# A change to a kernel

A Trainium2 kernel in Tile for eight cores. Each change is traced through the code before it is run; then its result is given, and at the end why.

## The inputs

From the reference program:

~~~python
kernel_name = 'mk_flamingo_gated_d1_seqx_r4_5b9086'
~~~

The reference program's inputs, by name, type and shape, before any split over the cores:

~~~text
x: bfloat16 [4, 512, 256]
ctx_1024: bfloat16 [4, 512, 256]
g_xattn: bfloat16 [1]
g_ffn: bfloat16 [1]
L0_xattn_Wq: bfloat16 [256, 256]
L0_xattn_bq: bfloat16 [256]
L0_xattn_Wk: bfloat16 [256, 256]
L0_xattn_bk: bfloat16 [256]
L0_xattn_Wv: bfloat16 [256, 256]
L0_xattn_bv: bfloat16 [256]
L0_xattn_Wo: bfloat16 [256, 256]
L0_xattn_bo: bfloat16 [256]
L0_ffn_q_node_w: bfloat16 [15, 256]
L0_ffn_q_node_b: bfloat16 [15]
L0_ffn_q_w1: bfloat16 [16, 256, 64]
L0_ffn_q_b1: bfloat16 [16, 64]
L0_ffn_q_w2: bfloat16 [16, 64, 256]
L0_ffn_q_b2: bfloat16 [16, 256]
L0_ffn_k_node_w: bfloat16 [15, 256]
L0_ffn_k_node_b: bfloat16 [15]
L0_ffn_k_w1: bfloat16 [16, 256, 64]
L0_ffn_k_b1: bfloat16 [16, 64]
L0_ffn_k_w2: bfloat16 [16, 64, 256]
L0_ffn_k_b2: bfloat16 [16, 256]
L0_ffn_v_node_w: bfloat16 [15, 256]
L0_ffn_v_node_b: bfloat16 [15]
L0_ffn_v_w1: bfloat16 [16, 256, 64]
L0_ffn_v_b1: bfloat16 [16, 64]
L0_ffn_v_w2: bfloat16 [16, 64, 256]
L0_ffn_v_b2: bfloat16 [16, 256]
~~~

## The kernel

This version passes the check below.

~~~python
from contextlib import ExitStack
import ml_dtypes
import numpy as np
import concourse.bass as bass
from concourse import mybir
from concourse.kernels.custom_comms.operand import DstId, get_peer_info, remote_transfer
from concourse.libnrt import PhysicalAddress, logical_to_physical_core_id
F32 = mybir.dt.float32
F16 = mybir.dt.float16
BF = mybir.dt.bfloat16
ACT = mybir.ActivationFunctionType
ALU = mybir.AluOpType
AX = mybir.AxisListType
BIG = 2.0**100
SHIFT = -16 * float(np.log(2.0))
NODE_POS = {"k": 0, "v": 32, "q": 64}
def input_shard_spec():
    b = ("core_a", "core_b")
    return {"x": (b, None, None), "ctx_1024": (b, None, None)}
def _tree_matrix():
    rows = np.zeros((16, 16), np.float32)
    for leaf in range(16):
        node = leaf + 15
        rights = 0
        while node > 0:
            parent = (node - 1) // 2
            right = node == 2 * parent + 2
            rows[parent, leaf] = 1.0 if right else -1.0
            rights += int(right)
            node = parent
        rows[15, leaf] = -rights
    return rows
def kernel(tc, ins, outs):
    nc = tc.nc
    out = outs[0]
    PE, V, S, G, SP = nc.tensor, nc.vector, nc.scalar, nc.gpsimd, nc.sync
    tree = _tree_matrix()
    bf = ml_dtypes.bfloat16
    def u16(m):
        return np.ascontiguousarray(m).view(np.uint16).reshape(128, -1)
    rm = np.zeros((128, 2), np.float32)
    for h in range(8):
        rm[16 * h : 16 * h + 16, h % 2] = 1.0
    c1 = np.concatenate([u16(np.eye(128).astype(bf)), u16(np.eye(128, dtype=np.float16)), u16(rm)], axis=1)
    c_1 = nc.inline_tensor(c1.view(bf), name="c_1")
    pl = np.zeros((128, 96), np.float16)
    nb = np.zeros((128, 2), bf)
    pm = np.zeros((96, 1024), bf)
    for n in NODE_POS.values():
        pl[n : n + 16, n : n + 16] = tree
        pl[n + 15, n + 16] = 1.0
        nb[n + 15] = 1.0
        pm[n : n + 16] = np.repeat(np.eye(16), 64, axis=1) * -BIG
    future = [np.arange(128)[:, None] > 2 * np.arange(64)[None, :] + p for p in range(2)]
    fm = (np.concatenate(future, axis=1) * -BIG).astype(bf)
    c2 = np.concatenate([u16(fm), u16(pl), u16(nb), u16(np.eye(128, dtype=np.float32))], axis=1)
    c_2 = nc.inline_tensor(c2.view(bf), name="c_2")
    c_pm = nc.inline_tensor(pm, name="c_pm")
    mk = np.zeros((2, 128, 256), np.float32)
    for p in range(2):
        mk[p] = np.where(np.arange(256)[None, :] <= 2 * np.arange(128)[:, None] + p, 0.0, -1e30)
    c_mask = nc.inline_tensor(mk, name="c_mask")
    with (
        tc.sbuf_pool(name="w", bufs=1) as W,
        tc.sbuf_pool(name="wk", bufs=2) as WK,
        tc.psum_pool(name="ps", bufs=3) as PS,
        tc.psum_pool(name="po", bufs=1) as PO,
    ):
        idle = W.tile([128, 512], BF, name="idle")
        warm = W.tile([128, 2], F32, name="warm")
        V.memset(warm[:], 0.0)
        V.memset(idle[:], 0.0)
        obank = PO.tile([128, 512], F32, name="obank")
        o_acc = obank[:, 0:272].rearrange("p (h d) -> p h d", h=16)
        V.memset(obank[:, 272:512], 0.0)
        par = V.snap(V.partition_id() % 2)
        kvpeer = W.tile([128, 2, 2, 256], F16, name="kvpeer")
        every = W.tile([128, 2, 8, 256], BF, name="every")
        def sb(shape, dt, name, src=None):
            t = W.tile(shape, dt, name=name)
            if src is not None:
                SP.dma_start(out=t[:], in_=src)
            return t
        wraw = {}
        def loadw(n, eng=SP):
            wraw[n] = W.tile([128, 2, 256], BF, name=n + "_raw")
            eng.dma_start(out=wraw[n][:], in_=ins["L0_xattn_" + n].rearrange("(t p) d -> p t d", p=128))
        S.activation(warm[:, 0:1], warm[:, 1:2], ACT.Exp)
        x2 = W.tile([128, 2, 512], BF, name="x2")
        S.dma_start(out=x2[:], in_=ins["x"][0].rearrange("(t q two) d -> q t (two d)", t=2, two=2))
        cs1 = sb([128, 260], BF, "cs1", c_1[:, :])
        idbf = cs1[:, 0:128]
        id16 = cs1[:, 128:256].bitcast(F16)
        rowm = cs1[:, 256:260].bitcast(F32)
        loadw("Wk")
        ctx_sb = W.tile([128, 4, 256], BF, name="ctx_sb")
        cv = ins["ctx_1024"][0].rearrange("(t p) d -> p t d", p=128)
        SP.dma_start(out=ctx_sb[:, 0:2], in_=cv[:, 0:2])
        loadw("Wq", S)
        bcb = W.tile([128, 4], BF, name="bcb")
        G.dma_start(out=bcb[:, 0:2], in_=ins["L0_xattn_bq"].rearrange("(t p) -> p t", p=128))
        G.dma_start(out=bcb[:, 2:4], in_=ins["L0_xattn_bk"].rearrange("(t p) -> p t", p=128))
        cs2 = sb([128, 482], BF, "cs2", c_2[:, :])
        pleaf = cs2[0:96, 128:224].bitcast(F16)
        nbc = cs2[0:96, 224:225]
        id32 = cs2[:, 226:482].bitcast(F32)
        loadw("Wv")
        SP.dma_start(out=ctx_sb[:, 2:4], in_=cv[:, 2:4])
        x_sb = W.tile([128, 2, 256], BF, name="x_sb")
        future = W.tile([128, 64], BF, name="future")
        nw_raw = W.tile([96, 256], BF, name="nw_raw")
        V.memset(nw_raw[:], 0.0)
        b2_s = W.tile([96, 3, 256], BF, name="b2_s")
        V.memset(b2_s[:], 0.0)
        V.memset(every[:, 0], 0.0)
        V.memset(every[:, 1, 0:4], 0.0)
        for r in range(4, 8, 2):
            S.copy(every[:, 1, r : r + 2], idle.rearrange("p (r d) -> p r d", r=2))
        w1, w2, w1raw = {}, {}, {}
        def load1(n):
            w1raw[n] = sb([128, 16, 128], BF, "w1r" + n, ins[f"L0_ffn_{n}_w1"].rearrange("l (p e) h -> p l (e h)", e=2))
            w1[n] = W.tile([128, 2, 16, 64], BF, name="w1" + n)
        def load2(n):
            w2[n] = sb([128, 8, 256], BF, "w2" + n, ins[f"L0_ffn_{n}_w2"].rearrange("(m l) h o -> (l h) m o", l=2))
        def loadb(i, n):
            o = NODE_POS[n]
            SP.dma_start(out=pm_s[o + 16 : o + 17, :], in_=ins[f"L0_ffn_{n}_b1"].rearrange("l h -> (l h)").unsqueeze(0))
            SP.dma_start(out=b2_s[o : o + 16, i, :], in_=ins[f"L0_ffn_{n}_b2"][:, :])
        pm_s = sb([96, 1024], BF, "pm_s", c_pm[:, :])
        bvb = sb([128, 256], BF, "bvb", ins["L0_xattn_bv"][:].unsqueeze(0).to_broadcast([128, 256]))
        gg = W.tile([128, 2], BF, name="gg")
        SP.dma_start(out=gg[:, 0:1], in_=ins["g_xattn"][:].unsqueeze(0).to_broadcast([128, 1]))
        loadw("Wo")
        bob = sb([128, 256], BF, "bob", ins["L0_xattn_bo"][:].unsqueeze(0).to_broadcast([128, 256]))
        load1("k")
        for n, o in NODE_POS.items():
            SP.dma_start(out=nw_raw[o : o + 15, :], in_=ins[f"L0_ffn_{n}_node_w"][:, :])
        for i, n in enumerate(NODE_POS):
            loadb(i, n)
        load2("k")
        for n, o in NODE_POS.items():
            SP.dma_start(out=nbc[o : o + 15, :], in_=ins[f"L0_ffn_{n}_node_b"][:].unsqueeze(1))
        load1("v")
        load2("v")
        load1("q")
        load2("q")
        SP.dma_start(out=gg[:, 1:2], in_=ins["g_ffn"][:].unsqueeze(0).to_broadcast([128, 1]))
        phalf = W.tile([128, 1], F32, name="phalf")
        G.memset(phalf[:], -0.5)
        shift = W.tile([128, 1], F32, name="shift")
        G.memset(shift[:], SHIFT)
        PT = [W.tile([128, 2 * t + 2, 16, 128], BF, name=f"PT{t}") for t in range(2)]
        for t in range(2):
            G.memset(PT[t][:, 2 * t + 1, :, 0:64], 0.0)
        V16 = W.tile([128, 4, 16, 17], F16, name="V16")
        nsel = W.tile([96, 2, 3, 128], F16, name="nsel")
        def ps(dt=F32, n=512):
            return PS.tile([128, n], dt, tag="m", name="m")
        def fill(n, w=128):
            for _ in range(n):
                PE.matmul(obank[:, 272 : 272 + w], lhsT=idle[:, 0:128], rhs=idle[:, 0:w], start=False, stop=True, skip_group_check=True)
        wT = {}
        def transw(n, copy):
            p = ps(BF, 1024)
            for dc in range(2):
                for oc in range(2):
                    PE.transpose(p[:, dc * 256 + oc * 128 : dc * 256 + (oc + 1) * 128], wraw[n][:, oc, dc * 128 : (dc + 1) * 128], idbf[:])
            wT[n] = W.tile([128, 2, 256], BF, name=n + "_T")
            copy(wT[n][:], p[:, 0:512].rearrange("p (a b) -> p a b", a=2))
        def layernorm(src, dst, t):
            st = WK.tile([128, 6], F32, name="st")
            ag = WK.tile([128, 2], F32, name="ag")
            rs = WK.tile([128, 1], F32, name="rs")
            V.bn_stats(st[:], src[:, t, :])
            V.bn_aggr(ag[:], st[:])
            V.tensor_scalar(rs[:], ag[:, 1:2], 1e-5, None, op0=ALU.add)
            G.tensor_tensor(rs[:], rs[:], phalf[:], op=ALU.pow)
            return lambda: V.tensor_scalar(dst[:, t, :], src[:, t, :], ag[:, 0:1], rs[:, 0:1], op0=ALU.subtract, op1=ALU.mult)
        xn = W.tile([128, 2, 256], F16, name="xn")
        xst = W.tile([128, 2, 6], F32, name="xst")
        xag = W.tile([128, 2, 2], F32, name="xag")
        xrs = W.tile([128, 2], F32, name="xrs")
        bcol = W.tile([128, 4], F32, name="bcol")
        bqm = W.tile([128, 2, 2], F32, name="bqm")
        xnT = W.tile([128, 2, 256], F16, name="xnT")
        Q32 = W.tile([128, 2, 2, 256], F16, name="Q32")
        ctxT = W.tile([128, 2, 512], BF, name="ctxT")
        KT = W.tile([128, 2, 512], F16, name="KT")
        tg = W.tile([128, 2], F32, name="tg")
        xb = W.tile([128, 2, 256], F32, name="xb")
        tgbo = W.tile([128, 256], F32, name="tgbo")
        nbn = W.tile([96, 1], F32, name="nbn")
        def arrange(n, half):
            ls = slice(8 * half, 8 * half + 8)
            G.tensor_copy(w1[n][:, :, ls], w1raw[n][:, ls].rearrange("p l (e h) -> p e l h", e=2))
        def x_stats(t):
            V.bn_stats(xst[:, t], x2[:, t, bass.ds(par * 256, 256)])
            V.bn_aggr(xag[:, t], xst[:, t])
        def x_scale(t):
            V.tensor_scalar(xrs[:, t : t + 1], xag[:, t, 1:2], 1e-5, None, op0=ALU.add)
            G.tensor_tensor(xrs[:, t : t + 1], xrs[:, t : t + 1], phalf[:], op=ALU.pow)
        def x_norm(t):
            x_stats(t)
            x_scale(t)
        def x_apply(t):
            xt = x2[:, t, bass.ds(par * 256, 256)]
            V.tensor_scalar(xn[:, t, :], xt, xag[:, t, 0:1], xrs[:, t : t + 1], op0=ALU.subtract, op1=ALU.mult)
        def ctx_transpose(half):
            hs = slice(half * 256, half * 256 + 256)
            p = ps(BF, 1024)
            for dc in range(2):
                for t in range(2):
                    PE.transpose(p[:, dc * 256 + t * 128 : dc * 256 + (t + 1) * 128], ctx_sb[:, 2 * half + t, dc * 128 : (dc + 1) * 128], idbf[:])
            V.tensor_copy(ctxT[:, :, hs], p[:, 0:512].rearrange("p (a b) -> p a b", a=2))
        def keys(half, gs, on_act=False):
            hs = slice(half * 256, half * 256 + 256)
            for g in gs:
                p = ps()
                for dc in range(2):
                    PE.matmul(p[:, 0:256], lhsT=wT["Wk"][:, dc, g * 128 : (g + 1) * 128], rhs=ctxT[:, dc, hs], start=dc == 0, stop=dc == 1)
                if not on_act:
                    V.tensor_scalar(KT[:, g, hs], p[:, 0:256], bcol[:, 2 + g : 3 + g], None, op0=ALU.add)
                else:
                    S.activation(KT[:, g, hs], p[:, 0:256], ACT.Identity, bias=bcol[:, 2 + g : 3 + g])
        def qtrans(t):
            ts = slice(t * 128, (t + 1) * 128)
            p = ps(F16, 1024)
            for dc in range(2):
                PE.transpose(p[:, dc * 128 : (dc + 1) * 128], xn[:, t, dc * 128 : (dc + 1) * 128], id16[:])
            V.tensor_copy(xnT[:, :, ts], p[:, 0:256].rearrange("p (a b) -> p a b", a=2))
        def queries(t, g, on_act=()):
            ts = slice(t * 128, (t + 1) * 128)
            p = ps()
            for dc in range(2):
                PE.matmul(p[:, 0:128], lhsT=wT["Wq"][:, dc, g * 128 : (g + 1) * 128], rhs=xnT[:, dc, ts], start=dc == 0, stop=dc == 1)
            for hh in range(2):
                if hh in on_act:
                    S.activation(Q32[:, g, hh, ts], p[:, 0:128], ACT.Identity, bias=bqm[:, hh, g : g + 1], scale=rowm[:, hh : hh + 1])
                else:
                    V.tensor_scalar(Q32[:, g, hh, ts], p[:, 0:128], bcol[:, g : g + 1], rowm[:, hh : hh + 1], op0=ALU.add, op1=ALU.mult)
        def vals(kbs):
            for kb in kbs:
                p = ps()
                for dc in range(2):
                    PE.matmul(p[:, 0:256], lhsT=ctxT[:, dc, kb * 128 : (kb + 1) * 128], rhs=wT["Wv"][:, dc, :], start=dc == 0, stop=dc == 1)
                V.tensor_tensor(V16[:, kb, :, 0:16], p[:, 0:256].rearrange("p (h d) -> p h d", h=16), bvb[:].rearrange("p (h d) -> p h d", h=16), op=ALU.add)
        idx = {"k": 0, "v": 1, "q": 2}
        O16 = W.tile([128, 2, 256], F16, name="O16")
        x1 = W.tile([128, 2, 256], F32, name="x1")
        z = W.tile([128, 2, 256], F32, name="z")
        zh = W.tile([128, 2, 2, 128], F16, name="zh")
        zl = W.tile([128, 2, 2, 128], F16, name="zl")
        sel = W.tile([96, 2, 128], F16, name="sel")
        nwT = W.tile([128, 2, 96], BF, name="nwT")
        def node_weights():
            p = ps(BF, 1024)
            nwv = nw_raw.rearrange("n (p e) -> n e p", e=2)
            for e in range(2):
                PE.transpose(p[:, e * 96 : (e + 1) * 96], nwv[:, e, :], idbf[0:96, 0:96])
            V.tensor_copy(nwT[:], p[:, 0:192].rearrange("p (a b) -> p a b", a=2))
        def heads(j):
            r, g, hh = j // 4, j // 2 % 2, j % 2
            return 8 * g + 2 * r + hh
        keep = W.tile([128, 64], BF, name="keep")
        def drop_future(a):
            dst = PT[1][:, 3, 8 * a : 8 * a + 8, 64:128]
            V.tensor_tensor(dst, dst, keep[:].unsqueeze(1).to_broadcast([128, 8, 64]), op=ALU.min)
        def score(t, kb, a, ST):
            q0 = 128 * t if kb < 2 * t + 1 else 128 * t + 64
            w = 128 * (t + 1) - q0
            diag = kb >= 2 * t and kb < 3
            s = ST.tile([128, 1024], F32, tag="st", name="st")
            halves = s.rearrange("p (i x) -> p i x", i=2)[:, :, 0 : 4 * w].rearrange("p i (h q) -> p i h q", h=4)
            for i in range(2 if diag else 0):
                PE.matmul(halves[:, i, :, 0:64], lhsT=idbf[:], rhs=future[:].unsqueeze(1).to_broadcast([128, 4, 64]), start=True, stop=False, skip_group_check=True)
            for g in range(2):
                for i in range(2):
                    r = 2 * a + i
                    rs = slice(32 * r, 32 * r + 32)
                    c0 = i * 512 + g * 2 * w
                    PE.matmul(s[:, c0 : c0 + 2 * w], lhsT=KT[rs, g, kb * 128 : (kb + 1) * 128], rhs=Q32[rs, g, :, q0 : q0 + w], start=not diag, stop=True, skip_group_check=diag)
            dst = PT[t][:, kb, 8 * a : 8 * a + 8, 128 - w : 128]
            S.activation(dst.rearrange("p (i h) q -> p i h q", i=2), halves, ACT.Exp, bias=shift[:, 0:1], scale=0.25)
        rcs = W.tile([128, 2, 16], F32, name="rcs")
        def normalize(t, o):
            V.reciprocal(rcs[:, t], o[:, :, 16])
            V.tensor_tensor(O16[:, t, :].rearrange("p (h d) -> p h d", h=16), o[:, :, 0:16], rcs[:, t].unsqueeze(2).to_broadcast([128, 16, 16]), op=ALU.mult)
        flag = W.tile([1, 1], mybir.dt.int32, name="flag")
        def guard():
            ge = WK.tile([128, 32], F32, name="ge")
            rv = rcs.rearrange("p t h -> p (t h)")
            V.tensor_scalar(ge[:], rv, 2.0**-110, None, op0=ALU.is_ge)
            V.scalar_tensor_tensor(ge[:], rv, 2.0**100, ge[:], op0=ALU.is_le, op1=ALU.mult)
            ok = WK.tile([128, 2], F32, name="ok")
            G.memset(ok[:, 1:2], 1.0)
            V.tensor_reduce(ok[:, 0:1], ge[:], axis=AX.X, op=ALU.min)
            yield
            p = ps()
            PE.matmul(p[0:1, 0:1], lhsT=ok[:, 0:1], rhs=ok[:, 1:2], start=True, stop=True)
            V.tensor_copy(flag[:], p[0:1, 0:1])
            yield
        def attend_with_max():
            masks = W.tile([128, 2, 256], F32, name="masks")
            S.dma_start(out=masks[:], in_=c_mask.rearrange("two q k -> q two k"))
            mask = W.tile([128, 256], F32, name="mask")
            V.tensor_copy(mask[:], masks[:, bass.ds(par, 1)].rearrange("q o k -> q (o k)"))
            quad = W.tile([128, 4], F32, name="quad")
            V.memset(quad[:], 0.0)
            for r in range(4):
                V.memset(quad[32 * r : 32 * r + 32, r : r + 1], 1.0)
            with tc.For_i(0, 16) as h:
                g, r, hh = h // 8, h % 8 // 2, h % 2
                qh = WK.tile([128, 256], F16, name="qh")
                qv = Q32.rearrange("p g h q -> p (g h) q")
                V.tensor_copy(qh[:], qv[:, bass.ds(g * 2 + hh, 1)].rearrange("p o q -> p (o q)"))
                m = WK.tile([128, 1], F32, name="mh")
                V.tensor_copy(m[:], quad[:, bass.ds(r, 1)])
                V.tensor_scalar(qh[:], qh[:], m[:, 0:1], None, op0=ALU.mult)
                kh = WK.tile([128, 512], F16, name="kh")
                V.tensor_copy(kh[:], KT[:, bass.ds(g, 1)].rearrange("p o k -> p (o k)"))
                vh = WK.tile([128, 4, 17], F16, name="vh")
                V.tensor_copy(vh[:], V16[:, :, bass.ds(h, 1)].rearrange("p k o d -> p k (o d)"))
                for t in range(2):
                    nk = 256 * (t + 1)
                    p = ps()
                    PE.matmul(p[:, 0:nk], lhsT=qh[:, t * 128 : (t + 1) * 128], rhs=kh[:, 0:nk], start=True, stop=True)
                    s = WK.tile([128, 512], F32, name="s")
                    if t:
                        V.tensor_copy(s[:, 0:256], p[:, 0:256])
                    V.tensor_tensor(s[:, nk - 256 : nk], p[:, nk - 256 : nk], mask[:], op=ALU.add)
                    mx = WK.tile([128, 1], F32, name="mx")
                    V.tensor_reduce(mx[:], s[:, 0:nk], axis=AX.X, op=ALU.max, negate=True)
                    nmx = WK.tile([128, 1], F32, name="nmx")
                    V.tensor_scalar(nmx[:], mx[:], 0.25, None, op0=ALU.mult)
                    P = WK.tile([128, 512], F16, name="P")
                    S.activation(P[:, 0:nk], s[:, 0:nk], ACT.Exp, bias=nmx[:, 0:1], scale=0.25)
                    pt = ps(F16, 1024)
                    for kb in range(nk // 128):
                        PE.transpose(pt[:, kb * 128 : (kb + 1) * 128], P[:, kb * 128 : (kb + 1) * 128], id16[:])
                    Pt = WK.tile([128, 512], F16, name="Pt")
                    S.copy(Pt[:, 0:nk], pt[:, 0:nk])
                    o = o_acc
                    for kb in range(nk // 128):
                        PE.matmul(o[:, 0, :], lhsT=Pt[:, kb * 128 : (kb + 1) * 128], rhs=vh[:, kb, :], start=kb == 0, stop=kb == nk // 128 - 1)
                    rc = WK.tile([128, 1], F32, name="rc")
                    V.reciprocal(rc[:], o[:, 0, 16:17])
                    V.tensor_scalar(O16[:, t, bass.ds(h * 16, 16)], o[:, 0, 0:16], rc[:, 0:1], None, op0=ALU.mult)
        def values(t, order):
            o = o_acc
            for n, kb in enumerate(order):
                for j in range(16):
                    PE.matmul(o[:, heads(j), :], lhsT=PT[t][:, kb, j, :], rhs=V16[:, kb, heads(j), :], start=n == 0 and j == 0, stop=n == len(order) - 1 and j == 15, skip_group_check=True)
                    if j % 8 == 7:
                        yield
            normalize(t, o)
            yield
        def project(t):
            yield 3
            OT = WK.tile([128, 2, 128], F16, name="OT")
            p = ps(F16, 1024)
            for dc in range(2):
                PE.transpose(p[:, dc * 128 : (dc + 1) * 128], O16[:, t, dc * 128 : (dc + 1) * 128], id16[:])
            V.tensor_copy(OT[:], p[:, 0:256].rearrange("p (a b) -> p a b", a=2))
            yield 2
            p = ps()
            for dc in range(2):
                PE.matmul(p[:, 0:256], lhsT=OT[:, dc, :], rhs=wT["Wo"][:, dc, :], start=dc == 0, stop=dc == 1)
            V.scalar_tensor_tensor(x1[:, t, :], p[:, 0:256], tg[:, 0:1], xb[:, t, :], op0=ALU.mult, op1=ALU.add)
            apply = layernorm(x1, z, t)
            yield 9
            apply()
            yield 0
            zv = z[:, t, :].rearrange("n (p e) -> n e p", e=2)
            p = ps()
            for e in range(2):
                PE.transpose(p[:, e * 128 : (e + 1) * 128], zv[:, e, :], id32[:])
            pz = p[:, 0:256].rearrange("p (a b) -> p a b", a=2)
            V.tensor_copy(zh[:, t], pz)
            V.tensor_tensor(zl[:, t], pz, zh[:, t], op=ALU.subtract)
            yield 3
            p = ps()
            for e in range(2):
                PE.matmul(p[0:96, 0:128], lhsT=nwT[:, e, :], rhs=zh[:, t, e, :], start=e == 0, stop=False)
            yield 2
            for e in range(2):
                PE.matmul(p[0:96, 0:128], lhsT=nwT[:, e, :], rhs=zl[:, t, e, :], start=False, stop=e == 1)
            bits = WK.tile([96, 128], F16, name="bits")
            V.tensor_scalar(bits[:], p[0:96, 0:128], nbn[:, 0:1], None, op0=ALU.is_ge)
            yield 2
            p = ps()
            PE.matmul(p[0:96, 0:128], lhsT=pleaf[:], rhs=bits[:], start=True, stop=True)
            for n, o in NODE_POS.items():
                V.tensor_scalar(nsel[o : o + 32, t, idx[n], :], p[o : o + 32, 0:128], 0.0, None, op0=ALU.not_equal)
            V.tensor_scalar(sel[:, t, :], p[0:96, 0:128], 0.0, None, op0=ALU.is_equal)
        KV2 = [W.tile([128, 2, 256], F16, name=f"KV2_{t}") for t in range(2)]
        Q2 = W.tile([128, 2, 2, 128], F16, name="Q2")
        evac = [0]
        done = set()
        def relu(dst, src, on_act=False):
            evac[0] += 1
            if evac[0] % 2 and not on_act:
                V.tensor_scalar(dst, src, 0.0, None, op0=ALU.max)
            else:
                S.activation(dst, src, ACT.Relu)
        hpool = []
        def hidden_mm(n, t, half, mm, p):
            m = 4 * half + mm
            sl = p[:, mm * 128 : (mm + 1) * 128]
            for e in range(2):
                PE.matmul(sl, lhsT=w1[n][:, e, 2 * m : 2 * m + 2, :].rearrange("p l h -> p (l h)"), rhs=zh[:, t, e, :], start=e == 0, stop=False)
            PE.matmul(sl, lhsT=pm_s[:, m * 128 : (m + 1) * 128], rhs=nsel[:, t, idx[n], :], start=False, stop=True)
        held = []
        def hidden(n, t, hT, hold=False):
            for half in range(2):
                p = ps() if (n, t, half) == ("k", 0, 0) else hpool[0].tile([128, 512], F32, tag="h", name="h")
                if hold:
                    held.append(p)
                for mm in range(4):
                    hidden_mm(n, t, half, mm, p)
                    if mm == 3 and not hold:
                        relu(hT[:, 4 * half : 4 * half + 4, :], p.rearrange("p (a b) -> p a b", a=4), t == 0 and n != "q")
                    yield
            if hold:
                for half in range(2):
                    relu(hT[:, 4 * half : 4 * half + 4, :], held[half].rearrange("p (a b) -> p a b", a=4), True)
            done.add(("h", n, t))
        def leaves(n, t, hT):
            i = idx[n]
            p = ps()
            if n == "v":
                for m in range(8):
                    PE.matmul(p[:, 0:256], lhsT=hT[:, m, :], rhs=w2[n][:, m, :], start=m == 0, stop=False)
                    if m % 2:
                        yield
                PE.matmul(p[:, 0:256], lhsT=sel[:, t, :], rhs=b2_s[:, i, :], start=False, stop=True)
                V.tensor_copy(KV2[t][:, 1, :], p[:, 0:256])
            else:
                for oc in range(2):
                    sl = p[:, oc * 128 : (oc + 1) * 128]
                    for m in range(8):
                        PE.matmul(sl, lhsT=w2[n][:, m, oc * 128 : (oc + 1) * 128], rhs=hT[:, m, :], start=m == 0, stop=False)
                        if m % 4 == 3:
                            yield
                    PE.matmul(sl, lhsT=b2_s[:, i, oc * 128 : (oc + 1) * 128], rhs=sel[:, t, :], start=False, stop=True)
                if n == "k":
                    V.tensor_copy(KV2[t][:, 0, :], p[:, 0:256])
                else:
                    V.tensor_copy(Q2[:, t], p[:, 0:256].rearrange("p (a b) -> p a b", a=2))
            done.add((n, t))
        def hidden_again(n, t, hT):
            with tc.For_i(0, 8) as m:
                wc = WK.tile([128, 2, 128], BF, name="wc")
                V.tensor_copy(wc[:], w1[n][:, :, bass.ds(2 * m, 2), :].rearrange("p e l h -> p e (l h)"))
                pc = WK.tile([96, 128], BF, name="pc")
                V.tensor_copy(pc[:], pm_s[:, bass.ds(m * 128, 128)])
                p = ps()
                for e in range(2):
                    PE.matmul(p[:, 0:128], lhsT=wc[:, e, :], rhs=zh[:, t, e, :], start=e == 0, stop=False)
                PE.matmul(p[:, 0:128], lhsT=pc[:], rhs=nsel[:, t, idx[n], :], start=False, stop=True)
                V.tensor_scalar(hT[:, bass.ds(m, 1), :].rearrange("p o q -> p (o q)"), p[:, 0:128], 0.0, None, op0=ALU.max)
        def held_again():
            with tc.For_i(0, 4) as mm:
                for half in range(2):
                    m = 4 * half + mm
                    wc = WK.tile([128, 2, 128], BF, name="wc")
                    V.tensor_copy(wc[:], w1["q"][:, :, bass.ds(2 * m, 2), :].rearrange("p e l h -> p e (l h)"))
                    pc = WK.tile([96, 128], BF, name="pc")
                    V.tensor_copy(pc[:], pm_s[:, bass.ds(m * 128, 128)])
                    p = ps()
                    for e in range(2):
                        PE.matmul(p[:, 0:128], lhsT=wc[:, e, :], rhs=zh[:, 0, e, :], start=e == 0, stop=False)
                    PE.matmul(p[:, 0:128], lhsT=pc[:], rhs=nsel[:, 0, idx["q"], :], start=False, stop=True)
                    V.tensor_copy(held[half][:, bass.ds(mm * 128, 128)], p[:, 0:128])
        def key_leaves_again(hT):
            acc = W.tile([128, 256], F32, name="acc")
            p = ps()
            for oc in range(2):
                PE.matmul(p[:, oc * 128 : (oc + 1) * 128], lhsT=b2_s[:, 0, oc * 128 : (oc + 1) * 128], rhs=sel[:, 0, :], start=True, stop=True)
            V.tensor_copy(acc[:], p[:, 0:256])
            with tc.For_i(0, 8) as m:
                wc = WK.tile([128, 256], BF, name="wc2")
                V.tensor_copy(wc[:], w2["k"][:, bass.ds(m, 1), :].rearrange("p o c -> p (o c)"))
                hc = WK.tile([128, 128], F16, name="hc")
                V.tensor_copy(hc[:], hT[:, bass.ds(m, 1), :].rearrange("p o q -> p (o q)"))
                p = ps()
                for oc in range(2):
                    PE.matmul(p[:, oc * 128 : (oc + 1) * 128], lhsT=wc[:, oc * 128 : (oc + 1) * 128], rhs=hc[:], start=True, stop=True)
                V.tensor_tensor(acc[:], acc[:], p[:, 0:256], op=ALU.add)
            V.tensor_copy(KV2[0][:, 0, :], acc[:])
        pend = [None]
        def second():
            if pend[0] is not None and next(pend[0], "end") == "end":
                pend[0] = None
        def pipeline(work, flush=True, early=False):
            for n, t, hT in work:
                hold = (n, t) == ("q", 0)
                g = hidden(n, t, hT, hold)
                for c in range(8):
                    next(g)
                    if c == 7 and not hold:
                        next(g, None)
                    yield
                    for _ in range(0 if hold else 2 if c >= 4 else 5 if early and c == 3 else 0):
                        if pend[0] is not None:
                            second()
                            yield
                if hold:
                    next(g, None)
                while pend[0] is not None:
                    second()
                    yield
                pend[0] = leaves(n, t, hT)
            while flush and pend[0] is not None:
                second()
                yield
        def new_hT():
            return WK.tile([128, 8, 128], F16, name="hT", bufs=6)
        def merge(main, side):
            for n in side:
                for _ in range(n):
                    next(main, None)
            for _ in main:
                pass
        fin = W.tile([128, 2, 256], BF, name="fin")
        hctx = ExitStack()
        with ExitStack() as comm:
            def engines(arm, rank, to):
                a, b = (PhysicalAddress.from_phys(logical_to_physical_core_id(arm.logical - arm.logical % 8 + r, arm.node_id_4, trn_type="TRN2")) for r in (rank, to))
                return get_peer_info(a, b).peer_dma_mask
            def send(to, sem, src, dst_of, own=None):
                for arm in tc.SwitchCoreId([mybir.EngineType.Pool], n=128):
                    rank = arm.logical % 8
                    base = arm.logical - rank
                    peer = PhysicalAddress.from_phys(logical_to_physical_core_id(base + to(rank), arm.node_id_4, trn_type="TRN2"))
                    info = get_peer_info(arm.pa, peer)
                    dst = dst_of(rank)
                    part = src
                    if own and rank == 0:
                        part, dst = src[:, 0:own], dst[:, 0:own]
                    cc.remote_dma_fused(
                        [remote_transfer(dst_ids=[DstId(rid=peer.rid, pnc=peer.pnc)], dma_engine_mask=info.peer_dma_mask, remote_sem=cc.sems[sem(rank)].sem, src=part, dst=dst)]
                    )
            with tc.manual_schedule(engines={mybir.EngineType.PE, mybir.EngineType.Activation, mybir.EngineType.DVE, mybir.EngineType.Pool}):
                PE.addr_align(256, offset=190, max_nops=0)
                fill(15, 240)
                transw("Wk", S.copy)
                x_norm(0)
                transw("Wq", S.copy)
                V.tensor_copy(bcol[:], bcb[:])
                for c in range(2):
                    V.tensor_scalar(bqm[:, c], bcol[:, 0:2], rowm[:, c : c + 1], None, op0=ALU.mult)
                V.bn_stats(xst[:, 1], x2[:, 1, bass.ds(par * 256, 256)])
                x_apply(0)
                V.bn_aggr(xag[:, 1], xst[:, 1])
                x_scale(1)
                G.memset(V16[:, :, :, 16:17], 1.0)
                G.memset(nsel[:], 0.0)
                ctx_transpose(0)
                qtrans(0)
                V.tensor_copy(future[:], cs2[:, bass.ds(par * 64, 64)])
                keys(0, (0,), True)
                queries(0, 0)
                queries(0, 1, (0, 1))
                keys(0, (1,))
                transw("Wv", V.tensor_copy)
                x_apply(1)
                with tc.psum_pool(name="st", bufs=2) as ST:
                    v0, v1 = values(0, [0, 1]), values(1, [0, 1, 2, 3])
                    pj = project(0)
                    def go(g, n=1):
                        for _ in range(n):
                            next(g, None)
                    score(0, 0, 0, ST)
                    score(0, 0, 1, ST)
                    qtrans(1)
                    transw("Wo", V.tensor_copy)
                    queries(1, 0)
                    queries(1, 1)
                    score(0, 1, 0, ST)
                    vals((0,))
                    V.tensor_copy(x_sb[:], x2[:, :, bass.ds(par * 256, 256)])
                    vals((1,))
                    score(0, 1, 1, ST)
                    S.activation(tg[:, 0:1], gg[:, 0:1], ACT.Tanh)
                    G.tensor_scalar(tgbo[:], bob[:], tg[:, 0:1], None, op0=ALU.mult)
                    G.tensor_tensor(xb[:, 0, :], tgbo[:], x_sb[:, 0, :], op=ALU.add)
                    G.tensor_scalar(nbn[:], nbc, -1.0, None, op0=ALU.mult)
                    arrange("k", 0)
                    score(1, 0, 0, ST)
                    ctx_transpose(1)
                    V.tensor_scalar(keep[:], future[:], 0.0, 3e38, op0=ALU.is_equal, op1=ALU.mult)
                    go(v0, 2)
                    fill(2)
                    go(v0, 3)
                    keys(1, (0,), True)
                    score(1, 0, 1, ST)
                    node_weights()
                    go(pj, 2)
                    score(1, 1, 0, ST)
                    go(pj)
                    keys(1, (1,), True)
                    fill(4)
                    arrange("k", 1)
                    G.tensor_tensor(xb[:, 1, :], tgbo[:], x_sb[:, 1, :], op=ALU.add)
                    score(1, 1, 1, ST)
                    vals((2,))
                    score(1, 2, 0, ST)
                    go(v1, 2)
                    go(pj)
                    vals((3,))
                    cc = comm.enter_context(tc.collective(replica_groups=[list(range(8))], shared_outs=[kvpeer[:], every[:]], sems=9))
                    for n in ("v", "q"):
                        arrange(n, 0)
                        arrange(n, 1)
                    go(pj)
                    score(1, 2, 1, ST)
                    go(pj)
                    go(v1, 2)
                    go(pj)
                    score(1, 3, 0, ST)
                    go(pj)
                    score(1, 3, 1, ST)
                    drop_future(0)
                    drop_future(1)
                H = hctx.enter_context(tc.psum_pool(name="h", bufs=3))
                X = hctx.enter_context(tc.psum_pool(name="x", bufs=1))
                hpool.append(H)
                p1, gd = project(1), guard()
                def before():
                    yield 4
                    go(v1, 2)
                    yield 3
                    go(v1, 3)
                    go(p1)
                    yield 5
                    go(p1)
                    next(gd)
                    yield 2
                    go(p1)
                    yield 2
                    next(gd)
                    yield 5
                    go(p1)
                    S.activation(tg[:, 1:2], gg[:, 1:2], ACT.Tanh)
                    yield 4
                    go(p1)
                    yield 4
                hk, hv = new_hT(), new_hT()
                main = pipeline([("k", 0, hk), ("v", 0, hv), ("q", 0, new_hT())], flush=False)
                for n in before():
                    for _ in range(n):
                        next(main)
            safe = nc.values_load(flag[0:1, 0:1], min_val=0, max_val=128)
            with tc.If(safe < 128):
                attend_with_max()
                for t in range(2):
                    again = project(t)
                    for _ in range(9 if t == 0 else 5):
                        next(again, None)
                hidden_again("k", 0, hk)
                key_leaves_again(hk)
                hidden_again("v", 0, hv)
                held_again()
            with tc.manual_schedule(engines={mybir.EngineType.PE, mybir.EngineType.Activation, mybir.EngineType.DVE, mybir.EngineType.Pool}):
                go(p1, 2)
                next(main)
                next(main)
                go(p1)
                for _ in main:
                    pass
                for _ in pipeline([("k", 1, new_hT()), ("q", 1, new_hT())], flush=False):
                    pass
            parts = [(0, KV2[0][:], kvpeer[:, 0]), (1, KV2[1][:, 0], kvpeer[:, 1, 0]), (2, KV2[1][:, 1], kvpeer[:, 1, 1])]
            def exchange(some):
                for i, src, dst in some:
                    send(lambda r: r ^ 1, lambda r: i, src, lambda r: dst)
                for i, src, dst in some:
                    cc.wait_inc(cc.sems[i], 16, acquire=[dst])
            exchange(parts[0:2])
            kv = [KV2[0][:], kvpeer[:, 0], KV2[1][:], kvpeer[:, 1]]
            def softmax2(t):
                p = X.tile([128, 512], F32, tag="x", name="x")
                for j in range(4):
                    for oc in range(2):
                        PE.matmul(p[:, j * 128 : (j + 1) * 128], lhsT=Q2[:, t, oc, :], rhs=kv[j][:, 0, oc * 128 : (oc + 1) * 128], start=oc == 0, stop=oc == 1)
                mx = WK.tile([128, 1], F32, name="mx2")
                V.tensor_reduce(mx[:], p[:], axis=AX.X, op=ALU.max, negate=True)
                nmx = WK.tile([128, 1], F32, name="nmx2")
                V.tensor_scalar(nmx[:], mx[:], 0.0625, None, op0=ALU.mult)
                P2 = WK.tile([128, 512], F16, name="P2")
                den = WK.tile([128, 1], F32, name="den2")
                S.activation(P2[:], p[:], ACT.Exp, bias=nmx[:, 0:1], scale=0.0625, accum_out=den[:, 0:1])
                yield
                pt = ps(F16, 1024)
                for j in range(4):
                    PE.transpose(pt[:, j * 128 : (j + 1) * 128], P2[:, j * 128 : (j + 1) * 128], id16[:])
                PT2 = WK.tile([128, 512], F16, name="PT2")
                V.tensor_copy(PT2[:], pt[:, 0:512])
                rs = WK.tile([128, 1], F32, name="rs2")
                V.reciprocal(rs[:], den[:])
                rt = WK.tile([128, 1], F32, name="rt2")
                V.tensor_tensor(rt[:], rs[:], tg[:, 1:2], op=ALU.mult)
                yield
                po = ps() if t else X.tile([128, 512], F32, tag="x", name="x")
                for j in range(4):
                    PE.matmul(po[:, 0:256], lhsT=PT2[:, j * 128 : (j + 1) * 128], rhs=kv[j][:, 1, :], start=j == 0, stop=j == 3)
                    if j == 2:
                        yield
                V.scalar_tensor_tensor(fin[:, t, :], po[:, 0:256], rt[:, 0:1], x1[:, t, :], op0=ALU.mult, op1=ALU.add)
                yield
            s0, s1 = softmax2(0), softmax2(1)
            with tc.manual_schedule(engines={mybir.EngineType.PE, mybir.EngineType.Activation, mybir.EngineType.DVE}):
                rest = pipeline([("v", 1, new_hT())], early=True)
                for _ in range(4):
                    next(rest)
                next(s0)
                while ("h", "v", 1) not in done:
                    next(rest)
                next(s1)
                for _ in rest:
                    pass
                next(s0)
                next(s1)
                next(s0)
                next(s1)
            exchange(parts[2:3])
            with tc.manual_schedule(engines={mybir.EngineType.PE, mybir.EngineType.DVE}):
                next(s0)
                next(s1)
            hctx.close()
            groups = [(0, 2, 4, 6), (1, 5), (3, 7)]
            slots = [slice(2, 8, 2), slice(1, 8, 4), slice(3, 8, 4)]
            group_of = {r: i for i, ranks in enumerate(groups) for r in ranks}
            for t in range(2):
                send(lambda r: 0, lambda r: 3 + 3 * t + group_of[r], fin[:, t, :], lambda r: every[:, t, r, :], own=2)
            for t in range(2):
                for i, ranks in enumerate(groups):
                    for arm in tc.SwitchCoreId([mybir.EngineType.Pool], n=128):
                        if arm.logical % 8 == 0:
                            cc.wait_inc(cc.sems[3 + 3 * t + i], sum(engines(arm, r, 0).bit_count() for r in ranks), acquire=[every[:, t, slots[i]]])
            ov = out.rearrange("b (t q two) d -> t q b two d", t=2, two=2)
            for arm in tc.SwitchCoreId([mybir.EngineType.SP], n=128):
                if arm.logical % 8 == 0:
                    for t in range(2):
                        SP.dma_start(out=ov[t][:, 0, 0], in_=fin[:, t, :])
                    for t in range(2):
                        for dst, i in ((ov[t][:, 1:4, 0], 0), (ov[t][:, 0:4:2, 1], 1), (ov[t][:, 1:4:2, 1], 2)):
                            SP.dma_start(out=dst, in_=every[:, t, slots[i]])
~~~

## The check

Each version is built for the chip and then run in the instruction-level simulator with its race detector on. The run must end, and the outputs must be finite and agree with the reference within bounds. A version can fail by a data race, a semaphore race, a deadlock, NaN or inf, wrong values, a read of memory that it has not written, or a refusal by the build. The simulator fills memory that was never written with NaN and refuses most reads of bytes that still belong to an earlier tile. Tile gives a tile its slot at its first write; tiles of one tag take their slots in the order in which the code first writes them, while other ready work may be reordered; a deadlock over slots is found when the kernel is built.

## Change 1, to the kernel above

~~~diff
--- before.py
+++ after.py
@@ -631,15 +631,13 @@
                     go(v1, 2)
                     yield 3
                     go(v1, 3)
+                    next(gd)
                     go(p1)
-                    yield 5
-                    go(p1)
+                    yield 3
                     next(gd)
                     yield 2
                     go(p1)
-                    yield 2
-                    next(gd)
-                    yield 5
+                    yield 9
                     go(p1)
                     S.activation(tg[:, 1:2], gg[:, 1:2], ACT.Tanh)
                     yield 4
~~~

### Trace

1. The diff has one hunk, inside `before()`.
   - `next(gd)` is added after `go(v1, 3)`. It touches `rcs`, `ge` and `ok`.
   - `yield 5` and `go(p1)` go out and `yield 3` comes in, ahead of the kept `next(gd)`. That `next(gd)` becomes the guard's second step: a tag `m` PSUM tile and `flag`.
   - `yield 2`, `next(gd)`, `yield 5` become `yield 9`. The remaining `go(p1)` calls stay.

2. Does `main` still advance by the same amount? The old yields are 4+3+5+2+2+5+4+4 = 29. The new ones are 4+3+3+2+9+4+4 = 29. The point at which `main` stops before `values_load` is therefore the same, and `held`, `hk` and the k leaves are in the state that the `If` block expects.

3. Does the earlier guard read `rcs` too soon? `values(1, [0, 1, 2, 3])` yields 4×2 = 8 times, then runs `normalize` on the ninth `next`. The calls are 2+2 in the score section, then 2, then 3, which makes 9. So `V.reciprocal(rcs[:, t], ...)` for t=1 is issued before `next(gd)`. For t=0, `go(v0, 2)` and `go(v0, 3)` make 5, and that generator has 4 yields before `normalize`. Both halves of `rcs` are written, and Tile orders the accesses across engines.

4. Does the second guard step still produce `flag`? It now comes at main count 4+3+3 = 10, after 8 chunks of k and 2 of v. `ok[:, 1:2]` and `ok[:, 0:1]` were both written in the first step. The k leaves generator has not started, since `pend` is drained only at c >= 4, so the guard's `m` tile has room among three slots. `flag` is written before `values_load`.

5. How many steps does `p1` get? `project(1)` advances as follows:
   - #1 stops at `yield 3`, with nothing issued.
   - #2 makes `OT`.
   - #3 makes `x1` and the layernorm statistics.
   - #4 runs `apply()`.
   - #5 transposes `z` and writes `zh`, `zl`.
   - #6 issues the `zh` node matmuls.
   - #7 issues the `zl` matmuls and `bits`.
   - #8 issues the `pleaf` matmul and writes `nsel` and `sel`.

   Old `before()`: five `go(p1)` calls, at main counts 7, 12, 14, 21 and 25. New: counts 7, 12, 21 and 25, which is four. After the `If`, `go(p1, 2)` and one `go(p1)` add three. The old total is 8; the new total is 7.

6. What does the missing eighth step leave out? Step #7 is now the last: it writes `bits` and stops at `yield 2`. The lines `V.tensor_scalar(nsel[o : o + 32, t, idx[n], :], ...)` and `V.tensor_scalar(sel[:, t, :], p[0:96, 0:128], 0.0, None, op0=ALU.is_equal)` never run for t=1. No later `go(p1)` exists.

7. Can another writer cover them? `nsel` has `G.memset(nsel[:], 0.0)`, so `nsel[:, 1]` holds finite zeros. `hidden("k", 1)` then loses its leaf selection and bias, a wrong value but a finite one. `sel` is allocated as `W.tile([96, 2, 128], F16, name="sel")` with no memset. In the `If` block, `again` for t=1 advances only 5 steps, ending at `zl`, and the t=0 run of 9 writes only `sel[:, 0]`. So bytes `sel[:, 1, :]` have no writer on any path.

8. Who reads them? `leaves("k", 1, ...)` issues `PE.matmul(sl, lhsT=b2_s[:, i, oc * 128 : ...], rhs=sel[:, t, :], start=False, stop=True)` with t=1. The q leaves read the same `rhs`, and the v leaves use `lhsT=sel[:, t, :]`. The k leaves drain in the pipeline of `("k", 1), ("q", 1)`, at the c >= 4 chunks of q. The read is unconditional on every core. `W` has bufs=1 and a distinct name, so these are bytes no earlier instruction filled.

9. Does the delayed `p1` cause a slot deadlock before that? The `p` tile of #6 now stays open across two `next(main)` calls until #7. Besides it, at most one leaves tile of tag `m` is open there, against three slots, and #7 needs only that `p`. The question closes without a cycle. In #5 the transposes read `z[:, 1]`, written by step #4 or rewritten inside the `If`, so that input exists.

10. Ranking: the read of `sel[:, 1, :]` is certain on every schedule. The unselected hidden units would give wrong values, but those would be judged only at the output. The unwritten operand holds NaN and is met earlier, at the k leaves of the second tile. The forecast is a read of never-written memory, which if let through would show as NaN in `KV2[1]`.

Verdict before the run: it reads memory that it has not written, or goes out of bounds (chance of passing: 2 in 100).

### Result

The version read memory that it had not written, or went out of bounds.

~~~text
concourse.bass_interp.WorkerFailure: Worker process crashed during simulation: 1 (exit code 1), 2 (exit code 1), 3 (exit code 1), 4 (exit code 1), 5 (exit code 1), 6 (exit code 1), 7 (exit code 1), 8 (exit code 1)
Worker 1 raised RuntimeError: Attempt to read data for sbuf tensor sel_212 (id: 61) accessed memory that's uninitialized
(The other workers' errors are in this exception's `raised`, and on stderr.)
~~~

## Trying a fix

Steps 5 to 7 found this fault: with seven advances, `project(1)` never writes `sel[:, 1, :]`, and the message's `sel_212` is likely that tile. The new `yield 9` merged two waits and lost the `go(p1)` at count 14. The repair must supply that eighth advance.

~~~diff
--- before.py
+++ after.py
@@ -638,5 +638,7 @@
                     yield 2
                     go(p1)
-                    yield 9
+                    yield 2
+                    go(p1)
+                    yield 7
                     go(p1)
                     S.activation(tg[:, 1:2], gg[:, 1:2], ACT.Tanh)
~~~

`p1` advances at counts 7, 12, 14, 21 and 25, then three times after the `If`: eight in all, so `nsel` and `sel` are written for t=1 before the leaves read them. The yields still sum to 29. Both guard steps stay early; the second needs one tag `m` slot at count 10, before the k leaves start. The remaining risk is a hidden ordering fault of the moved guard, which looks small. Chance of passing: 95 in 100.

The patched version passed the check.

The run confirms that the eighth advance of `p1` is enough for the check; the patched version was not run on a chip. The patch cures the fault, keeps both guard steps early, and gives up only the unbroken `yield 9`. Making the last `go(p1)` after the `If` a `go(p1, 2)` would also restore the count, untested. One correction: "merged two waits" should be three, since `yield 9` spans counts 12 to 21, formerly 2+2+5.

## Why change 1 failed

The deciding rule is in the code: a generator's body runs only as far as it is advanced. `project(1)` has seven yields, and the code after the last one runs on an eighth `next`. Before the change, five calls in `before()` and three after the `If` supplied exactly eight, with none to spare.

A chip would be harmed (not run): `sel[:, 1]` would hold whatever bytes lay there, and `nsel[:, 1]` would stay zero, so leaf selection and first-layer bias for tile 1 would be lost.

The trace in hindsight. Step 6 decided it, on the count of step 5, and step 7 then ruled out other writers. The result leaves open which leaf matmul read first; the k leaves are likely, since they drain during the q hidden work. The second fault of step 7, zeros left in `nsel[:, 1]`, comes from the same missing call, and the patched version does not have it, since its eighth call writes `nsel`. The guard's second step stays at main count 10 in the patched version, so the guard's placement was not the cause.

To carry over. When an edit moves, adds or drops calls that step a generator by hand, count the remaining calls against the generator's yields plus its tail, and look for tiles that only the tail writes. An unchanged sum of the interleaved yields says nothing about that count.
